# A change to a kernel

A Trainium2 kernel in Tile for eight cores. Each change is traced through the code before it is run; then its result is given, and at the end why.

## The inputs

From the reference program:

~~~python
kernel_name = 'mk_audio_tower_d1_tok_audfeat512_r4_f85d8a'
~~~

The reference program's inputs, by name, type and shape, before any split over the cores:

~~~text
x: bfloat16 [8, 375, 128]
L0_tok_W_z: bfloat16 [128, 128, 2]
L0_tok_b_z: bfloat16 [128]
L0_tok_W_f: bfloat16 [128, 128, 2]
L0_tok_b_f: bfloat16 [128]
L0_tok_W_o: bfloat16 [128, 128, 2]
L0_tok_b_o: bfloat16 [128]
L0_attn_pos_emb: bfloat16 [511, 128]
L0_attn_ln_w: bfloat16 [128]
L0_attn_ln_b: bfloat16 [128]
L0_attn_Wq: bfloat16 [128, 128]
L0_attn_bq: bfloat16 [128]
L0_attn_Wk: bfloat16 [128, 128]
L0_attn_bk: bfloat16 [128]
L0_attn_Wv: bfloat16 [128, 128]
L0_attn_bv: bfloat16 [128]
L0_attn_Wo: bfloat16 [128, 128]
L0_attn_bo: bfloat16 [128]
L0_attn_Wp: bfloat16 [128, 128]
L0_attn_pos_bias_u: bfloat16 [128]
L0_attn_pos_bias_v: bfloat16 [128]
L0_ffn_gate_w: bfloat16 [128, 16]
L0_ffn_routing_bias: bfloat16 [16]
L0_ffn_w1: bfloat16 [16, 128, 1365]
L0_ffn_w2: bfloat16 [16, 128, 1365]
L0_ffn_w3: bfloat16 [16, 1365, 128]
L0_ffn_sw1: bfloat16 [128, 1365]
L0_ffn_sw2: bfloat16 [128, 1365]
L0_ffn_sw3: bfloat16 [1365, 128]
~~~

## The kernel

This version passes the check below. Parts that the changes do not touch are left out, as marked.

~~~python
import numpy as np
from concourse import mybir
import concourse.bass as bass
from concourse import dve_ops
F32 = mybir.dt.float32
BF = mybir.dt.bfloat16
F16 = mybir.dt.float16
I32 = mybir.dt.int32
U32 = mybir.dt.uint32
ACT = mybir.ActivationFunctionType
ALU = mybir.AluOpType
AX = mybir.AxisListType
T = 374
H = 1365
HP = 1408
NCH = 11
NE = 16
EPS = 1e-5
TOK = [(0, 128), (128, 128), (256, 118)]
def input_shard_spec():
    return {"x": (("core_a", "core_b", "hbm"), None, None)}
def kernel(tc, ins, outs):
    nc = tc.nc
    out = outs[0]
    with tc.sbuf_pool(name="const", bufs=1) as cp, tc.sbuf_pool(name="wts", bufs=1) as wp:
        body(tc, nc, ins, out, cp, wp)
def body(tc, nc, ins, out, cp, wp):
    V, A, P, G = nc.vector, nc.scalar, nc.tensor, nc.gpsimd
    ldp = tc.sbuf_pool(name="ldp", bufs=1)
    lp = ldp.__enter__()
    xr = lp.tile([128, 3, 128], BF, name="xr")
    nc.sync.dma_start(out=xr[0:125], in_=ins["x"][0].rearrange("(c p) d -> p c d", p=125))
    wtok = lp.tile([128, 3, 256], BF, name="wtok")
    vr1 = lp.tile([3, 128], BF, name="vr1")
    vr2 = lp.tile([8, 128], BF, name="vr2")
    watt = lp.tile([128, 5, 128], BF, name="watt")
    pos = lp.tile([128, 4, 128], BF, name="pos")
    gwb = lp.tile([128, 16], BF, name="gwb")
    rbb = lp.tile([128, 16], BF, name="rbb")
    def ld_tok(eng, i, k):
        eng.dma_start(out=wtok[:, i, :], in_=ins["L0_tok_W_" + k][:, :, :].rearrange("h d k -> h (d k)"))
    def ld_att(eng, i, k):
        eng.dma_start(out=watt[:, i, :], in_=ins["L0_attn_" + k][:, :])
    def ld_vec(eng, dst, i, k):
        eng.dma_start(out=dst[i:i + 1, :], in_=ins[k][:].unsqueeze(0))
    ld_tok(A, 0, "z")
    ld_tok(nc.sync, 1, "f")
    ld_vec(A, vr1, 0, "L0_tok_b_z")
    ld_vec(nc.sync, vr1, 1, "L0_tok_b_f")
    dmo = A.dma_start(out=wtok[:, 2, :], in_=ins["L0_tok_W_o"][:, :, :].rearrange("h d k -> h (d k)"))
    with tc.issue_after(dmo.ins):
        A.preload_act_table_set("sigmoid_and_others")
    ld_vec(nc.sync, vr1, 2, "L0_tok_b_o")
    idf = cp.tile([128, 128], F32, name="idf")
    G.memset(idf[:], 1.0)
    G.affine_select(out=idf[:], in_=idf[:], pattern=[[-1, 128]], compare_op=ALU.is_equal, fill=0.0, base=0,
                    channel_multiplier=1)
    idb = cp.tile([128, 128], BF, name="idb")
    V.tensor_copy(idb[:], idf[:])
    idh = cp.tile([128, 128], F16, name="idh")
    idc = V.tensor_copy(idh[:], idf[:])
    mask = cp.tile([128, 8], F32, name="mask")
    G.memset(mask[:], 0.25)
    G.affine_select(out=mask[:], in_=mask[:], pattern=[[-16, 8]], compare_op=ALU.is_ge, fill=0.0, base=0,
                    channel_multiplier=1)
    G.affine_select(out=mask[:], in_=mask[:], pattern=[[16, 8]], compare_op=ALU.is_ge, fill=0.0, base=15,
                    channel_multiplier=-1)
    for i, k in enumerate(("ln_b", "bq", "bk", "pos_bias_u", "pos_bias_v", "ln_w", "bv", "bo")):
        ld_vec((nc.sync, G)[i % 2], vr2, i, "L0_attn_" + k)
    for i, k in enumerate(("Wq", "Wk", "Wv", "Wo", "Wp")):
        ld_att(nc.sync, i, k)
    nc.sync.dma_start(out=pos[:, 0:3, :], in_=ins["L0_attn_pos_emb"][0:384, :].rearrange("(c p) d -> p c d", p=128))
    nc.sync.dma_start(out=pos[0:127, 3, :], in_=ins["L0_attn_pos_emb"][384:511, :])
    G.dma_start(out=gwb[:], in_=ins["L0_ffn_gate_w"][:, :])
    G.dma_start(out=rbb[:], in_=ins["L0_ffn_routing_bias"][:].unsqueeze(0).to_broadcast([128, 16]))
    epc = cp.tile([128, 2], F32, name="epc")
    V.memset(epc[:, 0:1], EPS)
    V.memset(epc[:, 1:2], EPS * EPS)
    ones16 = cp.tile([128, 128], F16, name="ones16")
    V.memset(ones16[:], 1.0 / 128)
    onesd = cp.tile([128, 128], BF, name="onesd")
# ... lines 82 to 88 stand in the diff
        WB = pool.tile([128, n, HP], BF, name="W2" + tag)
        WC = pool.tile([128, n, NCH, 128], BF, name="W3" + tag)
        for w in (WA, WB):
            G.memset(w[:, :, H:HP], 0.0)
        G.memset(WC[64:128, :, 10, :], 0.0)
        res = {}
        for k, e in enumerate(experts):
            if e == NE:
                a, b, c = ins["L0_ffn_sw1"][:, :], ins["L0_ffn_sw2"][:, :], ins["L0_ffn_sw3"]
            else:
                a, b, c = ins["L0_ffn_w1"][e], ins["L0_ffn_w2"][e], ins["L0_ffn_w3"][e]
            nc.sync.dma_start(out=WA[:, k, 0:H], in_=a)
            nc.sync.dma_start(out=WB[:, k, 0:H], in_=b)
            nc.sync.dma_start(out=WC[:, k, 0:10, :].rearrange("p (c j) d -> p c (j d)", j=2),
                              in_=c[0:1280, :].rearrange("(c p j) d -> p c (j d)", p=128, j=2))
            nc.sync.dma_start(out=WC[0:85, k, 10, :], in_=c[1280:H, :])
            res[e] = (WA[:, k], WB[:, k], WC[:, k])
        return res
    h2T = cp.tile([128, T], F32, name="h2T")
# ... lines 108 to 113 stand in the diff
    rb = cp.tile([128, 16], F32, name="rb")
    with tc.sbuf_pool(name="att", bufs=1) as ap, tc.sbuf_pool(name="rot", bufs=3) as rp, \
            tc.sbuf_pool(name="scrp", bufs=5) as scr, tc.sbuf_pool(name="ptp", bufs=2) as ptp, \
            tc.psum_pool(name="psm", bufs=2) as pm, tc.psum_pool(name="pss", bufs=4) as pss, \
            tc.psum_pool(name="pst", bufs=2) as pst:
        QV = ap.tile([128, T * 32 + 32], F16, name="QV")
        qvz = QV[:].bitcast(F32)
        nz = (T * 32 + 32) // 2
        for a in range(0, nz, nz // 8 + 1):
            G.memset(qvz[:, a:min(nz, a + nz // 8 + 1)], 0.0)
        V4 = ap.tile([128, 3, 1152], F16, name="V4")
        with tc.issue_after(idc.ins):
            for c in range(3):
                V.memset(V4[:, c, :].bitcast(F32), 0.0)
        PP = ap.tile([128, 512], F16, name="PP")
        V.memset(PP[:, 510:512], 0.0)
        l16 = ap.tile([128, 384], F16, name="l16")
        V.memset(l16[:, T:384], 0.0)
        W = mkset(wp, [NE] + list(range(NEARLY)), "a")
        def bank(dt=F32):
            return pm.tile([128, 512 if dt == F32 else 1024], dt, name="mb", tag="mb")
        def banks(dt=F32):
            return pss.tile([128, 512 if dt == F32 else 1024], dt, name="ps", tag="ps")
        p = banks(BF)
        for c in range(3):
            P.transpose(p[:, c * 128:c * 128 + 125], xr[0:125, c, :], idb[0:125, 0:125])
        xT = ap.tile([128, 376], BF, name="xT")
        V.tensor_copy(xT[:, 0:375].rearrange("p (c t) -> p c t", c=3),
                      p[:, 0:384].rearrange("p (c t) -> p c t", c=3)[:, :, 0:125])
        p = banks(BF)
        P.transpose(p[:, 0:3], vr1[:], idb[0:3, 0:3])
        vc1 = ap.tile([128, 4], F32, name="vc1")
        V.tensor_copy(vc1[:, 0:3], p[:, 0:3])
        wtT = ap.tile([128, 6, 128], BF, name="wtT")
        gates = []
        for i, fn in enumerate((ACT.Tanh, ACT.Sigmoid, ACT.Sigmoid)):
            p = banks(BF)
            for k in range(2):
                P.transpose(p[:, k * 128:(k + 1) * 128], wtok[:, i, k::2], idb[:])
            if i == 1:
                A.activation(wtT[:, 2 * i:2 * i + 2, :].rearrange("p a b -> p (a b)"), p[:, 0:256], ACT.Copy)
            else:
                V.tensor_copy(wtT[:, 2 * i:2 * i + 2, :].rearrange("p a b -> p (a b)"), p[:, 0:256])
            p = bank()
            P.matmul(p[:, 0:T], lhsT=wtT[:, 2 * i, :], rhs=xT[:, 0:T], start=True, stop=False)
            P.matmul(p[:, 0:T], lhsT=wtT[:, 2 * i + 1, :], rhs=xT[:, 1:T + 1], start=False, stop=True)
            g = scr.tile([128, T], F32, name="scr", tag="scr")
            gact = A.activation(g[:], p[:, 0:T], fn, bias=vc1[:, i:i + 1])
            gates.append(g)
        z, f, o = gates
        with tc.issue_after(gact.ins):
            A.preload_act_table_set("natural_log_exp_and_others")
        zz = scr.tile([128, T], F32, name="scr", tag="scr")
        V.scalar_tensor_tensor(zz[:], f[:], 1.0, z[:], op0=ALU.subtract, op1=ALU.mult)
        cst = scr.tile([128, T], F32, name="scr", tag="scr")
        V.tensor_tensor_scan(cst[:], f[:], zz[:], 0.0, ALU.mult, ALU.subtract)
# ... lines 170 to 173 left out
        p = banks()
        P.matmul(p[:, 0:T], lhsT=ones16[:], rhs=h16[:], start=True, stop=True)
# ... lines 176 to 178 left out
        A.activation(sq[:], hc[:], ACT.Square, scale=64.0)
        p = banks()
        P.matmul(p[:, 0:T], lhsT=ones16[:], rhs=sq[:], start=True, stop=True)
        s1 = scr.tile([128, T], F32, name="scr", tag="scr")
        A.activation(s1[:], p[:, 0:T], ACT.Ln, scale=(1.0 + EPS) / 4096, bias=epc[:, 1:2])
        A.activation(s1[:], s1[:], ACT.Exp, scale=-0.5)
        rs1 = scr.tile([128, T], F32, name="scr", tag="scr")
        A.activation(rs1[:], p[:, 0:T], ACT.Ln, scale=1.0 / 4096, bias=epc[:, 0:1])
        A.activation(rs1[:], rs1[:], ACT.Exp, scale=-0.5)
        p = bank(BF)
        P.transpose(p[:, 0:8], vr2[:], idb[0:8, 0:8])
# ... lines 190 to 193 left out
        _, bq, bk, bu, bv_, lnw, bval, bo = [vc[:, i:i + 1] for i in range(8)]
        p = bank(BF)
        for i in range(5):
            P.transpose(p[:, i * 128:(i + 1) * 128], watt[:, i, :], idb[:])
        waT = ap.tile([128, 5, 128], BF, name="waT")
        A.activation(waT[:].rearrange("p a b -> p (a b)"), p[:, 0:640], ACT.Copy)
        p = bank(BF)
        for c in range(4):
            n = 128 if c < 3 else 127
            P.transpose(p[:, c * 128:c * 128 + n], pos[0:n, c, :], idb[0:n, 0:n])
        posT = ap.tile([128, 512], BF, name="posT")
        A.activation(posT[:, 0:511], p[:, 0:511], ACT.Copy)
        p = bank()
        P.matmul(p[:, 0:511], lhsT=waT[:, 4, :], rhs=posT[:, 0:511], start=True, stop=True)
        A.activation(PP[:, 0:511], p[:, 0:511], ACT.Copy)
        p = bank()
        for i in range(3):
            P.matmul(p[:, i:i + 1], lhsT=waT[:, i, :], rhs=lnbb[:], start=True, stop=True)
# ... lines 212 to 218 left out
        V.tensor_scalar(maskb[:], mask[:], vb[:, 4:5], None, op0=ALU.mult)
# ... lines 220 to 222 left out
        p = bank()
        P.matmul(p[:, 0:1], lhsT=waT[:, 3, :], rhs=bvh[:, 0:1], start=True, stop=False)
        P.matmul(p[:, 0:1], lhsT=waT[:, 3, :], rhs=bvh[:, 1:2], start=False, stop=True)
        boe = ap.tile([128, 1], F32, name="boe")
        V.tensor_add(boe[:], p[:, 0:1], bo)
        V.scalar_tensor_tensor(l16[:, 0:T], hc[:], lnw, s1[:], op0=ALU.mult, op1=ALU.mult)
        pq = banks()
        P.matmul(pq[:, 0:T], lhsT=waT[:, 0, :], rhs=l16[:, 0:T], start=True, stop=True)
        pk = banks()
        P.matmul(pk[:, 0:T], lhsT=waT[:, 1, :], rhs=l16[:, 0:T], start=True, stop=True)
        pv = banks()
        for c in range(3):
            P.matmul(pv[:, 128 * c:128 * c + 128], lhsT=l16[:, 128 * c:128 * c + 128], rhs=waT[:, 2, :], start=True,
# ... lines 236 to 240 left out
        for a, n in ((0, 192), (192, T - 192)):
            V.tensor_scalar(qu[:, a:a + n], pq[:, a:a + n], vb[:, 3:4], None, op0=ALU.add)
            for h in range(8):
                A.activation(QVb[:, a:a + n, 24 + h], pq[:, a:a + n], ACT.Identity, scale=mask[:, h:h + 1],
                             bias=maskb[:, h:h + 1])
            for h in range(8):
                V.tensor_scalar(QU[:, a:a + n, h], qu[:, a:a + n], mask[:, h:h + 1], None, op0=ALU.mult)
            if a == 0:
                V.tensor_scalar(K16[:], pk[:, 0:T], vb[:, 1:2], None, op0=ALU.add)
        A.activation(V4[:].rearrange("p c (h w) -> p c h w", w=144)[:, :, :, 0:16],
                     pv[:, 0:384].rearrange("p (c h w) -> p c h w", c=3, h=8), ACT.Copy)
        xab = ap.tile([128, T], F32, name="xab")
        G.tensor_mul(xab[:], hc[:], rs1[:])
        G.tensor_add(xab[:], xab[:], hT[:])
        G.tensor_scalar(xab[:], xab[:], boe[:], None, op0=ALU.add)
        pmn = bank()
        P.matmul(pmn[:, 0:T], lhsT=ones32[:], rhs=xab[:], start=True, stop=True)
        xac = ap.tile([128, T], F32, name="xac")
        V.tensor_sub(xac[:], xab[:], pmn[:, 0:T])
        wm = ap.tile([128, 1], F32, name="wm")
        V.tensor_reduce(wm[:], waT[:, 3, :], AX.X, ALU.add)
        wcf = ap.tile([128, 128], F32, name="wcf")
        V.tensor_scalar(wm[:], wm[:], 1.0 / 128, None, op0=ALU.mult)
        V.tensor_scalar(wcf[:], waT[:, 3, :], wm[:], None, op0=ALU.subtract)
        wch = ap.tile([128, 2, 128], F16, name="wch")
        V.tensor_copy(wch[:, 0, :], wcf[:])
        V.tensor_sub(wch[:, 1, :], wcf[:], wch[:, 0, :])
        V.tensor_copy(gw[:], gwb[:])
        V.tensor_copy(rb[:], rbb[:])
        O16 = ap.tile([128, T], F16, name="O16")
        PS, NM, PR, SM, PNs, PTT, PTB = {}, {}, {}, {}, {}, {}, {}
        def dims(t):
            nq = min(16, T - 16 * t)
            return nq, nq * 8
        def scores(t):
            q0 = 16 * t
            nq, m = dims(t)
            PS[t] = ps = banks()
            groups = [(g, min(4, nq - 4 * g)) for g in range(4) if nq > 4 * g]
            for s in range(4):
                for g, w in groups:
                    if s >= w:
                        continue
                    i = q0 + 4 * g + s
                    nm = min(T, i + 139)
                    o_ = ps[32 * g:32 * g + 8 * w]
                    P.matmul(o_[:, 0:nm], lhsT=QV[:, i * 32 + 24 - 8 * s: i * 32 + 24 - 8 * s + 8 * w],
                             rhs=PP[:, 373 - i:373 - i + nm], start=s == 0, stop=False,
                             tile_position=(0, 32 * g), skip_group_check=True)
                for g, w in groups:
                    if s >= w:
                        continue
                    i = q0 + 4 * g + s
                    nm = min(T, i + 139)
                    if nm < T:
                        j = (i + 1) * 32 + 24 - 8 * s
                        P.matmul(ps[32 * g:32 * g + 8 * w, nm:T], lhsT=QV[:, j:j + 8 * w],
                                 rhs=PP[:, 0:T - nm], start=False, stop=False,
                                 tile_position=(0, 32 * g), skip_group_check=True)
            for g, w in groups:
                i0 = q0 + 4 * g
                P.matmul(ps[32 * g:32 * g + 8 * w, 0:T], lhsT=QU[:, i0:i0 + w, :].rearrange("p a b -> p (a b)"),
                         rhs=K16[:], start=False, stop=True, skip_group_check=True, tile_position=(0, 32 * g))
        def rowmax(t):
            nq, m = dims(t)
            NM[t] = rp.tile([128, 1], F32, name="nmx")
            V.tensor_reduce(NM[t][0:m], PS[t][0:m, 0:T], AX.X, ALU.max, negate=True)
        def expo(t):
# ... lines 309 to 315 stand in the diff
            V.reciprocal(rc[0:m], SM[t][0:m])
            PNs[t] = rp.tile([128, T], F16, name="PN")
            V.tensor_scalar(PNs[t][0:m], PR[t][0:m], rc[0:m], None, op0=ALU.mult)
        def transp(t):
            nq, m = dims(t)
            PTT[t] = pt = pst.tile([128, 3, 128], F16, name="pt")
            for c, (t0, n) in enumerate(TOK):
                P.transpose(pt[0:n, c, 0:m], PNs[t][0:m, t0:t0 + n], idh[0:m, 0:m])
        def copyt(t):
            nq, m = dims(t)
            if t % 8 == 0:
                PTB[t // 8] = ptp.tile([128, 3, 8, 128], F16, name="PT")
            PT = PTB[t // 8]
            ql = 16 * (t % 8)
            src = PTT.pop(t)[:, :, 0:m].rearrange("p c (i h) -> p c h i", h=8)
            if t % 2 == 0:
                V.tensor_copy(PT[:, 0:2, :, ql:ql + nq], src[:, 0:2])
                V.tensor_copy(PT[0:118, 2, :, ql:ql + nq], src[0:118, 2])
            else:
                A.activation(PT[:, 0:2, :, ql:ql + nq], src[:, 0:2], ACT.Copy)
                A.activation(PT[0:118, 2, :, ql:ql + nq], src[0:118, 2], ACT.Copy)
        AVG = {7: (0, 128, 0), 15: (128, 128, 0), 19: (256, 64, 0), 23: (320, 54, 64)}
        def av(t):
            t0, n, po_ = AVG[t]
            pa = bank()
            for h in range(8):
                for c, (k0, kn) in enumerate(TOK):
# ... lines 343 to 349 stand in the diff
                    scores(t)
                if 0 <= t - 2 < 24:
                    transp(t - 2)
                if t - 4 in AVG:
# ... lines 354 to 390 stand in the diff
    nc.gpsimd.memset(tri[:], 1.0)
    nc.gpsimd.affine_select(out=tri[:], in_=tri[:], pattern=[[1, 128]], compare_op=ALU.is_ge, fill=0.0, base=0,
                            channel_multiplier=-1)
    onesb = cp.tile([128, 128], BF, name="onesb")
    nc.vector.memset(onesb[:], 1.0)
    one16 = cp.tile([128, 16], F32, name="one16")
    nc.vector.memset(one16[:], 1.0)
    io1 = cp.tile([128, 384], F16, name="io1")
# ... lines 399 to 522 stand in the diff
            for eng, R in ((P, RT), (A, RA), (V, RV)):
                R[e] = eng.shape_register(e % 4)
                eng.move_shape([R[e]], [[(1, nv[e])]])
        def onehot(e, c):
            if c == 0:
# ... lines 528 to 551 stand in the diff
            SQ[k] = rp4.tile([128, 384], BF, name="s")
            A.activation(S(SQ[k][:, 0:T], RA[e]), S(PAq.pop(k)[:, 0:T], RA[e]), ACT.Silu)
        def mmb(k):
            e, c = divmod(k, NCH)
            PBq[k] = bankb()
            P.matmul(S(PBq[k][:, 0:T], RT[e]), lhsT=W[e][1][:, csl(c)], rhs=S(X[e][:, 0:T], RT[e]), start=True, stop=True)
        def mult(k):
            e, c = divmod(k, NCH)
            if c == 0:
                HB[e] = rp.tile([128, 12, 384], BF, name="h", tag="h")
            V.custom_op(dve_ops.TENSOR_MUL_SAT, out=S(HB[e][:, c, 0:T], RV[e]), in0=S(PBq.pop(k)[:, 0:T], RV[e]),
                        in1=S(SQ.pop(k)[:, 0:T], RV[e]), s0=3e38, s1=-3e38)
        def mmy(e, c):
            if c == 0:
                PYq[e] = pY.tile([128, 512], F32, name="py", tag="py")
            P.matmul(S(PYq[e][:, 0:T], RT[e]), lhsT=W[e][2][:, c, :], rhs=S(HB[e][:, c, 0:T], RT[e]), start=c == 0,
                     stop=c == NCH - 1)
        def evacy(e):
            A.activation(S(ys[:, e % 2, 0:T], RA[e]), S(PYq.pop(e)[:, 0:T], RA[e]), ACT.Copy)
            nc.gpsimd.tensor_copy(YT[:, bass.ds(ov[e], T)], ys[:, e % 2, 0:T])
        YSTEP = {9: (0, 1), 10: (2,), 11: (3, 4), 12: (5,), 13: (6, 7), 14: (8,), 15: (9,), 16: (10,)}
        SKEW = 2
        pend = {}
        with tc.manual_schedule(engines={ET.PE, ET.Activation, ET.DVE}):
            shapes(0)
# ... lines 577 to 583 stand in the diff
            last = NE * NCH
            for k in range(last + 9):
                e, c = divmod(k, NCH)
                if k < last:
                    mma(k)
                    silu(k)
                if 0 <= k - SKEW < last:
                    mmb(k - SKEW)
                    mult(k - SKEW)
                for st, cs in YSTEP.items():
                    if (k - st) % NCH == 0 and 0 <= (k - st) // NCH < NE:
                        for cc in cs:
                            mmy((k - st) // NCH, cc)
                if (k - 17) % NCH == 0 and 0 <= (k - 17) // NCH < NE:
                    evacy((k - 17) // NCH)
                if e + 1 < NE:
                    if c == 2:
# ... lines 601 to 629 stand in the diff
            for m in range(4):
                nc.tensor.transpose(p[:, 128 * m:128 * m + 128], YT[:, 512 * q + 128 * m:512 * q + 128 * m + 128], idb[:])
            nc.scalar.activation(Yt[:, 4 * q:4 * q + 4, :].rearrange("p a b -> p (a b)"), p[:, 0:512], ACT.Copy)
        mine = fp.tile([128, 3, 128], BF, name="mine")
        for c in range(3):
# ... lines 635 to 641 stand in the diff
    every = fp.tile([128, 8, 3, 128], BF, name="every")
    with tc.collective(replica_groups=[list(range(8))], shared_outs=[every[:]], sems=1) as cc:
        (recv,) = cc.sems
        cc.remote_dma_broadcast_einops(every[:].rearrange("p r c d -> p r (c d)"), mine[:].rearrange("p c d -> p (c d)"),
                                       remote_sem=recv, repeat="R p f -> S p R f")
        cc.wait_inc(recv, 16, acquire=[every[:]])
    ev = every[:].rearrange("p r c d -> p r (c d)")
    nc.sync.dma_start(out=out[:, 0:372, :].rearrange("r (p c) d -> p r (c d)", c=3), in_=ev[0:124])
    nc.scalar.dma_start(out=out[:, 372:374, :].rearrange("r c d -> r (c d)").unsqueeze(0), in_=ev[124:125, :, 0:256])
~~~

## The check

Each version is built for the chip and then run in the instruction-level simulator with its race detector on. The run must end, and the outputs must be finite and agree with the reference within bounds. A version can fail by a data race, a semaphore race, a deadlock, NaN or inf, wrong values, a read of memory that it has not written, or a refusal by the build. The simulator fills memory that was never written with NaN and refuses most reads of bytes that still belong to an earlier tile. Tile gives a tile its slot at its first write; tiles of one tag take their slots in the order in which the code first writes them, while other ready work may be reordered; a deadlock over slots is found when the kernel is built.

## Change 1, to the kernel above

~~~diff
--- before.py
+++ after.py
@@ -82,7 +82,7 @@
     V.memset(onesd[:], 1.0 / 128)
     ones32 = cp.tile([128, 128], F32, name="ones32")
     V.memset(ones32[:], 1.0 / 128)
-    NEARLY = 13
+    NEARLY = 12
     def mkset(pool, experts, tag):
         n = len(experts)
         WA = pool.tile([128, n, HP], BF, name="W1" + tag)
@@ -108,6 +108,11 @@
     hc2 = cp.tile([128, 384], F32, name="hc2")
     yb = cp.tile([128, 384], BF, name="yb")
     rst = cp.tile([128, 4], F32, name="rst")
+    ssq = cp.tile([128, 4], F32, name="ssq")
+    ytok = cp.tile([128, 3, 128], BF, name="ytok")
+    hS = cp.tile([128, 12, 384], BF, name="hS")
+    K = ffn_consts(nc, cp)
+    chz, gl, top, idx, gm = (K[k] for k in ("chz", "g", "top", "idx", "gm"))
     V.memset(hc2[:, T:384], 0.0)
     V.memset(yb[:, T:384], 0.0)
     gw = cp.tile([128, 16], F32, name="gw")
@@ -309,7 +314,7 @@
             nq, m = dims(t)
             PR[t] = rp.tile([128, T], F16, name="P")
             SM[t] = rp.tile([128, 1], F32, name="sm")
-            A.activation(PR[t][0:m], PS.pop(t)[0:m, 0:T], ACT.Exp, bias=NM[t][0:m], accum_out=SM[t][0:m])
+            return A.activation(PR[t][0:m], PS.pop(t)[0:m, 0:T], ACT.Exp, bias=NM[t][0:m], accum_out=SM[t][0:m])
         def norm(t):
             nq, m = dims(t)
             rc = rp.tile([128, 1], F32, name="rc")
@@ -343,7 +348,40 @@
                     P.matmul(pa[:, 0:n], lhsT=V4[0:kn, c, 128 * h:128 * h + 128],
                              rhs=PTB[t // 8][0:kn, c, h, po_:po_ + n], start=(h == 0 and c == 0), stop=(h == 7 and c == 2))
             V.tensor_copy(O16[:, t0:t0 + n], pa[:, 0:n])
+        LN = {}
+        mhalf = ap.tile([128, 1], F32, name="mhalf")
+        G.memset(mhalf[:], -0.5)
+        def l1(c):
+            t0, n = TOK[c]
+            p = bank()
+            P.matmul(p[:, 0:n], lhsT=wch[:, 0, :], rhs=O16[:, t0:t0 + n], start=True, stop=False)
+            P.matmul(p[:, 0:n], lhsT=wch[:, 1, :], rhs=O16[:, t0:t0 + n], start=False, stop=True)
+            V.tensor_add(hc2[:, t0:t0 + n], p[:, 0:n], xac[:, t0:t0 + n])
+        def l2(c):
+            LN[c] = pt = bank()
+            P.transpose(pt[:, 0:128], hc2[:, 128 * c:128 * c + 128], idf[:])
+            P.matmul(pt[:, 128:144], lhsT=hc2[:, 128 * c:128 * c + 128], rhs=gw[:], start=True, stop=True)
+            junk = rp.tile([128, 128], F32, name="junk")
+            A.activation(junk[:], pt[:, 0:128], ACT.Square, accum_out=ssq[:, c:c + 1])
+            G.tensor_scalar(ssq[:, c:c + 1], ssq[:, c:c + 1], 1.0 / 128, EPS, op0=ALU.mult, op1=ALU.add)
+            G.tensor_tensor(rst[:, c:c + 1], ssq[:, c:c + 1], mhalf[:], op=ALU.pow)
+        def l3(c):
+            pt = LN.pop(c)
+            V.scalar_tensor_tensor(gl[:, c, 0:16], pt[:, 128:144], rst[:, c:c + 1], rb[:], op0=ALU.mult, op1=ALU.add)
+            V.max(top[:, c, :], gl[:, c, 0:16])
+            V.tensor_scalar(ytok[:, c, :], pt[:, 0:128], rst[:, c:c + 1], None, op0=ALU.mult)
+            V.tensor_copy(K["tpr"][:, c, 0:4], top[:, c, 0:4])
+            V.match_replace(gm[:, c, :], K["tpr"][:, c, :], gl[:, c, :], -3e38)
+            n = TOK[c][1]
+            V.tensor_tensor(chz[0:n, 2 + c, :], gl[0:n, c, 0:16], gm[0:n, c, 0:16], op=ALU.not_equal)
+            V.max_index(idx[:, c, :], top[:, c, :], gl[:, c, 0:16])
+        def l4(c):
+            t0, n = TOK[c]
+            p = bank(BF)
+            P.transpose(p[:, 0:128], ytok[:, c, :], idb[:])
+            V.tensor_copy(yb[:, t0:t0 + n], p[:, 0:n])
         ET = mybir.EngineType
+        STG = {12: (l1, 0), 13: (l2, 0), 14: (l3, 0), 15: (l4, 0), 20: (l1, 1), 21: (l2, 1), 22: (l3, 1), 23: (l4, 1)}
         with tc.manual_schedule(engines={ET.PE, ET.Activation, ET.DVE}):
             for t in range(24 + 4):
                 if t < 24:
@@ -354,37 +392,63 @@
                     av(t - 4)
                 if t < 24:
                     rowmax(t)
-                    expo(t)
+                    lexp = expo(t)
                 if 0 <= t - 1 < 24:
                     norm(t - 1)
                 if 0 <= t - 2 < 24:
                     copyt(t - 2)
-        p = bank()
-        P.matmul(p[:, 0:T], lhsT=wch[:, 0, :], rhs=O16[:], start=True, stop=False)
-        P.matmul(p[:, 0:T], lhsT=wch[:, 1, :], rhs=O16[:], start=False, stop=True)
-        V.tensor_add(hc2[:, 0:T], p[:, 0:T], xac[:])
-        sqb = ap.tile([128, 384], BF, name="sqb")
-        V.memset(sqb[:, T:384], 1.0)
-        A.activation(sqb[:, 0:T], hc2[:, 0:T], ACT.Square)
-        pvt = banks()
-        for c in range(3):
-            P.matmul(pvt[:, c:c + 1], lhsT=sqb[:, 128 * c:128 * c + 128], rhs=onesd[:, 0:1], start=True, stop=True)
-        A.activation(rst[:, 0:3], pvt[:, 0:3], ACT.Ln, bias=epc[:, 0:1])
-        A.activation(rst[:, 0:3], rst[:, 0:3], ACT.Exp, scale=-0.5)
-        pvf = banks()
-        P.matmul(pvf[:, 0:T], lhsT=onesd[:], rhs=sqb[:, 0:T], start=True, stop=True)
-        rs2 = scr.tile([128, T], F32, name="scr", tag="scr")
-        A.activation(rs2[:], pvf[:, 0:T], ACT.Ln, bias=epc[:, 0:1])
-        lact = A.activation(rs2[:], rs2[:], ACT.Exp, scale=-0.5)
-        with tc.issue_after(lact.ins):
-            A.preload_act_table_set("silu_and_others")
-        V.tensor_mul(yb[:, 0:T], hc2[:, 0:T], rs2[:])
+                if t in STG:
+                    STG[t][0](STG[t][1])
+        l1(2)
+        l2(2)
+        l3(2)
+        R = routing(tc, nc, cp, K, banks)
+        l4(2)
         p = bank()
         P.matmul(p[:, 0:T], lhsT=waT[:, 3, :], rhs=O16[:], start=True, stop=True)
         V.tensor_add(h2T[:], p[:, 0:T], xab[:])
+        with tc.issue_after(lexp.ins):
+            A.preload_act_table_set("silu_and_others")
+            w1, w2, _ = W[NE]
+            for t0, n in ((0, 256), (256, T - 256)):
+                for c in range(NCH):
+                    pa = banks()
+                    P.matmul(pa[:, 0:n], lhsT=w1[:, csl(c)], rhs=yb[:, t0:t0 + n], start=True, stop=True)
+                    pb = banks()
+                    P.matmul(pb[:, 0:n], lhsT=w2[:, csl(c)], rhs=yb[:, t0:t0 + n], start=True, stop=True)
+                    sl = rp.tile([128, 256], BF, name="sl")
+                    A.activation(sl[:, 0:n], pa[:, 0:n], ACT.Silu)
+                    V.tensor_mul(hS[:, c, t0:t0 + n], sl[:, 0:n], pb[:, 0:n])
     ldp.__exit__(None, None, None)
-    K = ffn_consts(nc, cp)
-    ffn_sparse(tc, nc, ins, out, cp, mkset, W, NEARLY, h2T, hc2, rst, yb, idf, idb, gw, rb, K)
+    ffn_sparse(tc, nc, ins, out, cp, mkset, W, NEARLY, h2T, ytok, hS, idf, idb, K, R)
+def routing(tc, nc, cp, K, banks):
+    V, P = nc.vector, nc.tensor
+    tri, onesb, chz = K["tri"], K["onesb"], K["chz"]
+    ET = mybir.EngineType
+    pc = banks()
+    for c in range(3):
+        P.matmul(pc[:, 0:16], lhsT=onesb[:], rhs=chz[:, 2 + c, :], start=c == 0, stop=c == 2)
+    pcu = banks()
+    for k, (w, b) in enumerate(((tri, 2), (onesb, 1), (onesb, 0))):
+        P.matmul(pcu[:, 0:48], lhsT=w[:], rhs=chz[:, b:b + 3, :].rearrange("p a b -> p (a b)"), start=k == 0, stop=k == 2)
+    cf = cp.tile([128, 16], F32, name="cf")
+    V.tensor_copy(cf[:], pc[:, 0:16])
+    regs = cp.tile([1, 32], I32, name="regs")
+    V.tensor_scalar(regs[:, 0:16], cf[0:1], 1.0, None, op0=ALU.max)
+    posm = cp.tile([128, 3, 16], F32, name="posm")
+    V.tensor_mul(posm[:], pcu[:, 0:48].rearrange("p (a b) -> p a b", b=16), chz[:, 2:5, :])
+    incl = cp.tile([128, 16], F32, name="incl")
+    V.tensor_tensor_scan(incl[:], K["one16"][:], cf[:], 0.0, ALU.mult, ALU.add)
+    off = cp.tile([128, 16], F32, name="off")
+    V.tensor_sub(off[:], incl[:], cf[:])
+    V.tensor_copy(regs[:, 16:32], off[0:1])
+    why = "a count of ones in a column of a 374-row 0/1 matrix, or a prefix sum of such counts that total 1496"
+    _, nv = nc.values_load_multi_w_load_instructions(
+        regs[0:1, 0:16], engines=[ET.PE, ET.Activation, ET.DVE], min_val=1, max_val=T,
+        skip_runtime_bounds_check_because=why)
+    _, ov = nc.values_load_multi_w_load_instructions(
+        regs[0:1, 16:32], engines=[ET.Pool], min_val=0, max_val=1496, skip_runtime_bounds_check_because=why)
+    return dict(posm=posm, off=off, nv=nv, ov=ov)
 def ffn_consts(nc, cp):
     K = {}
     tri = cp.tile([128, 128], BF, name="tri")
@@ -399,124 +463,100 @@
     nc.gpsimd.iota(io1[:], pattern=[[1, 384]], base=1, channel_multiplier=0, allow_small_or_imprecise_dtypes=True)
     io3 = cp.tile([128, 3, 128], F16, name="io3")
     nc.gpsimd.iota(io3[:], pattern=[[1, 3], [3, 128]], base=1, channel_multiplier=0, allow_small_or_imprecise_dtypes=True)
-    ios = cp.tile([128, 12], F32, name="ios")
-    nc.gpsimd.iota(ios[:], pattern=[[128, 12]], base=0, channel_multiplier=1, allow_small_or_imprecise_dtypes=True)
     chz = cp.tile([128, 5, 16], BF, name="chz")
     nc.vector.memset(chz[:], 0.0)
     g = cp.tile([128, 3, 20], F32, name="g")
     nc.vector.memset(g[:], 3e38)
-    TW = cp.tile([128, 3, 128], BF, name="TW")
-    nc.vector.memset(TW[:], 0.0)
+    top = cp.tile([128, 3, 8], F32, name="top")
+    tpr = cp.tile([128, 3, 8], F32, name="tpr")
+    nc.vector.memset(tpr[:], 3e38)
+    idx = cp.tile([128, 3, 8], U32, name="idx")
+    gm = cp.tile([128, 3, 20], F32, name="gm")
     tki = cp.tile([128, 3, 2], I32, name="tki")
     nc.gpsimd.iota(tki[:, :, 0], pattern=[[128, 3]], base=0, channel_multiplier=1)
     nc.vector.tensor_scalar(tki[:, :, 1], tki[:, :, 0], 1, None, op0=ALU.bitwise_and)
     nc.vector.tensor_scalar(tki[:, :, 0], tki[:, :, 0], 1, None, op0=ALU.logical_shift_right)
-    nc.vector.tensor_copy(TW[:, :, 0:2], tki[:])
-    return dict(tri=tri, onesb=onesb, one16=one16, io1=io1, io3=io3, ios=ios, chz=chz, g=g, TW=TW)
+    tkf = cp.tile([128, 3, 2], F32, name="tkf")
+    nc.vector.tensor_copy(tkf[:], tki[:])
+    io16 = cp.tile([128, 16], F32, name="io16")
+    nc.gpsimd.iota(io16[:], pattern=[[1, 16]], base=0, channel_multiplier=0, allow_small_or_imprecise_dtypes=True)
+    padc = cp.tile([128, 3, 4], F32, name="padc")
+    nc.gpsimd.memset(padc[:], -1.0)
+    nc.gpsimd.affine_select(out=padc[:], in_=padc[:], pattern=[[-128, 3], [0, 4]], compare_op=ALU.is_ge, fill=8191.0,
+                            base=T - 1, channel_multiplier=-1)
+    return dict(tri=tri, onesb=onesb, one16=one16, io1=io1, io3=io3, chz=chz, g=g, top=top, tpr=tpr, idx=idx, gm=gm,
+                tkf=tkf, io16=io16, padc=padc)
 def S(ap, r):
     return ap.shape_from_register(r)
 def csl(c):
     return slice((c // 2) * 256 + c % 2, (c // 2 + 1) * 256, 2) if c < 10 else slice(1280, HP)
-def ffn_sparse(tc, nc, ins, out, cp, mkset, W, NEARLY, h2T, hc2, rst, yb, idf, idb, gw, rb, K):
-    tri, onesb, io1, ios, chz, g, TW = (K[k] for k in ("tri", "onesb", "io1", "ios", "chz", "g", "TW"))
+def ffn_sparse(tc, nc, ins, out, cp, mkset, W, NEARLY, h2T, ytok, hS, idf, idb, K, R):
+    io1, top, tkf = K["io1"], K["top"], K["tkf"]
+    posm, off, nv, ov = R["posm"], R["off"], R["nv"], R["ov"]
     ET = mybir.EngineType
     with tc.sbuf_pool(name="ffn", bufs=1) as fp, tc.sbuf_pool(name="frot", bufs=2) as rp, \
-            tc.sbuf_pool(name="frot4", bufs=4) as rp4, tc.psum_pool(name="fpa", bufs=3) as pA, \
-            tc.psum_pool(name="fpb", bufs=3) as pB, tc.psum_pool(name="fpx", bufs=1) as pX, \
-            tc.psum_pool(name="fpy", bufs=1) as pY:
+            tc.sbuf_pool(name="frot4", bufs=4) as rp4, tc.psum_pool(name="fpa", bufs=4) as pA, \
+            tc.psum_pool(name="fpb", bufs=3) as pB, tc.psum_pool(name="fpy", bufs=1) as pY:
         W.update(mkset(fp, list(range(NEARLY, NE)), "b"))
         YT = fp.tile([128, 1880], BF, name="YT")
-        nc.gpsimd.memset(YT[:], 0.0)
-        TWp = fp.tile([32, 1880], BF, name="TWp")
-        nc.gpsimd.memset(TWp[:], 0.0)
+        nc.gpsimd.memset(YT[:].bitcast(F32), 0.0)
         ys = fp.tile([128, 2, 384], BF, name="ys")
-        nc.gpsimd.memset(ys[:], 0.0)
-        tws = fp.tile([32, 2, 384], BF, name="tws")
-        nc.gpsimd.memset(tws[:], 0.0)
+        nc.gpsimd.memset(ys[:].rearrange("p a b -> p (a b)").bitcast(F32), 0.0)
+        def banka(dt=F32):
+            return pA.tile([128, 512 if dt == F32 else 1024], dt, name="pa", tag="pa")
         def bankb(dt=F32):
             return pB.tile([128, 512 if dt == F32 else 1024], dt, name="pb", tag="pb")
-        pg = bankb()
-        for c in range(3):
-            nc.tensor.matmul(pg[:, 16 * c:16 * c + 16], lhsT=hc2[:, 128 * c:128 * c + 128], rhs=gw[:], start=True,
-                             stop=True)
-        pyt = bankb(BF)
-        for c in range(3):
-            nc.tensor.transpose(pyt[:, 128 * c:128 * c + 128], yb[:, 128 * c:128 * c + 128], idb[:])
-        ytok = fp.tile([128, 3, 128], BF, name="ytok")
-        nc.scalar.activation(ytok[:].rearrange("p a b -> p (a b)"), pyt[:, 0:384], ACT.Copy)
-        for c in range(3):
-            nc.vector.scalar_tensor_tensor(g[:, c, 0:16], pg[:, 16 * c:16 * c + 16], rst[:, c:c + 1], rb[:], op0=ALU.mult,
-                                           op1=ALU.add)
-        top = fp.tile([128, 3, 8], F32, name="top")
-        for c in range(3):
-            nc.vector.max(top[:, c, :], g[:, c, 0:16])
-        nc.vector.memset(top[:, :, 4:8], 3e38)
-        gm = fp.tile([128, 3, 20], F32, name="gm")
-        for c in range(3):
-            nc.vector.match_replace(gm[:, c, :], top[:, c, :], g[:, c, :], -3e38)
-        nc.vector.tensor_tensor(chz[:, 2:4, :], g[:, 0:2, 0:16], gm[:, 0:2, 0:16], op=ALU.not_equal)
-        nc.vector.tensor_tensor(chz[0:118, 4, :], g[0:118, 2, 0:16], gm[0:118, 2, 0:16], op=ALU.not_equal)
-        pc = bankb()
-        nc.tensor.matmul(pc[:, 0:16], lhsT=onesb[:], rhs=chz[:, 2, :], start=True, stop=False)
-        nc.tensor.matmul(pc[:, 0:16], lhsT=onesb[:], rhs=chz[:, 3, :], start=False, stop=False)
-        nc.tensor.matmul(pc[:, 0:16], lhsT=onesb[:], rhs=chz[:, 4, :], start=False, stop=True)
-        pcu = bankb()
-        nc.tensor.matmul(pcu[:, 0:48], lhsT=tri[:], rhs=chz[:, 2:5, :].rearrange("p a b -> p (a b)"), start=True, stop=False)
-        nc.tensor.matmul(pcu[:, 0:48], lhsT=onesb[:], rhs=chz[:, 1:4, :].rearrange("p a b -> p (a b)"), start=False, stop=False)
-        nc.tensor.matmul(pcu[:, 0:48], lhsT=onesb[:], rhs=chz[:, 0:3, :].rearrange("p a b -> p (a b)"), start=False, stop=True)
-        cf = fp.tile([128, 16], F32, name="cf")
-        nc.vector.tensor_copy(cf[:], pc[:, 0:16])
-        regs = fp.tile([1, 32], I32, name="regs")
-        nc.vector.tensor_scalar(regs[:, 0:16], cf[0:1], 1.0, None, op0=ALU.max)
-        posm = fp.tile([128, 3, 16], F32, name="posm")
-        nc.vector.tensor_mul(posm[:], pcu[:, 0:48].rearrange("p (a b) -> p a b", b=16), chz[:, 2:5, :])
-        incl = fp.tile([128, 16], F32, name="incl")
-        nc.vector.tensor_tensor_scan(incl[:], K["one16"][:], cf[:], 0.0, ALU.mult, ALU.add)
-        off = fp.tile([128, 16], F32, name="off")
-        nc.vector.tensor_sub(off[:], incl[:], cf[:])
-        nc.vector.tensor_copy(regs[:, 16:32], off[0:1])
-        why = "a count of ones in a column of a 374-row 0/1 matrix, or a prefix sum of such counts that total 1496"
-        _, nv = nc.values_load_multi_w_load_instructions(
-            regs[0:1, 0:16], engines=[ET.PE, ET.Activation, ET.DVE], min_val=1, max_val=T,
-            skip_runtime_bounds_check_because=why)
-        _, ov = nc.values_load_multi_w_load_instructions(
-            regs[0:1, 16:32], engines=[ET.Pool], min_val=0, max_val=1496, skip_runtime_bounds_check_because=why)
-        gs = fp.tile([128, 3, 16], F32, name="gs")
-        nc.vector.tensor_sub(gs[:], g[:, :, 0:16], top[:, :, 0:1].to_broadcast([128, 3, 16]))
-        th = fp.tile([128, 3, 16], F32, name="th")
-        nc.scalar.activation(th[:], gs[:], ACT.Tanh, scale=0.5)
-        ex = fp.tile([128, 3, 16], F32, name="ex")
+        w3 = W[NE][2]
+        py = pY.tile([128, 512], F32, name="py", tag="py")
+        for c in range(NCH):
+            nc.tensor.matmul(py[:, 0:T], lhsT=w3[:, c, :], rhs=hS[:, c, 0:T], start=c == 0, stop=c == NCH - 1)
+        accT = fp.tile([128, 384], F32, name="accT")
+        nc.vector.memset(accT[:, T:384], 0.0)
+        nc.vector.tensor_add(accT[:, 0:T], py[:, 0:T], h2T[:])
+        th = fp.tile([128, 3, 4], F32, name="th")
+        nc.vector.tensor_sub(th[:], top[:, :, 0:4], top[:, :, 0:1].to_broadcast([128, 3, 4]))
+        nc.scalar.activation(th[:], th[:], ACT.Tanh, scale=0.5)
+        ex = fp.tile([128, 3, 4], F32, name="ex")
         nc.vector.tensor_scalar(ex[:], th[:], -1.0, 1.0, op0=ALU.mult, op1=ALU.add)
         nc.vector.reciprocal(ex[:], ex[:])
         nc.vector.scalar_tensor_tensor(ex[:], th[:], 1.0, ex[:], op0=ALU.add, op1=ALU.mult)
-        nc.vector.tensor_mul(ex[:], ex[:], chz[:, 2:5, :])
         sm = fp.tile([128, 3], F32, name="gsm")
         nc.vector.tensor_reduce(sm[:], ex[:], AX.X, ALU.add)
-        nc.vector.tensor_scalar(sm[:], sm[:], 1e-30, None, op0=ALU.max)
         nc.vector.reciprocal(sm[:], sm[:])
-        nc.vector.tensor_mul(TW[:, :, 2:18], ex[:], sm[:].unsqueeze(2).to_broadcast([128, 3, 16]))
-        sel = fp.tile([128, 12, 16], F32, name="sel")
-        sel2 = fp.tile([128, 12, 16], F32, name="sel2")
-        iob = ios[:].unsqueeze(2).to_broadcast([128, 12, 16])
-        nc.vector.tensor_tensor(sel[:], iob, off[:].unsqueeze(1).to_broadcast([128, 12, 16]), op=ALU.is_ge)
-        nc.vector.tensor_tensor(sel2[:], iob, incl[:].unsqueeze(1).to_broadcast([128, 12, 16]), op=ALU.is_lt)
-        nc.gpsimd.tensor_mul(sel[:], sel[:], sel2[:])
-        h = rp.tile([128, 12, 384], BF, name="h", tag="h")
-        w1, w2, w3 = W[NE]
-        for c in range(NCH):
-            pa = pA.tile([128, 512], F32, name="pa", tag="pa")
-            pb = bankb()
-            nc.tensor.matmul(pa[:, 0:T], lhsT=w1[:, csl(c)], rhs=yb[:, 0:T], start=True, stop=True)
-            nc.tensor.matmul(pb[:, 0:T], lhsT=w2[:, csl(c)], rhs=yb[:, 0:T], start=True, stop=True)
-            s = rp4.tile([128, 384], BF, name="s")
-            nc.scalar.activation(s[:, 0:T], pa[:, 0:T], ACT.Silu)
-            nc.vector.tensor_mul(h[:, c, 0:T], s[:, 0:T], pb[:, 0:T])
-        py = pY.tile([128, 512], F32, name="py", tag="py")
-        for c in range(NCH):
-            nc.tensor.matmul(py[:, 0:T], lhsT=w3[:, c, :], rhs=h[:, c, 0:T], start=c == 0, stop=c == NCH - 1)
-        accT = fp.tile([128, 384], F32, name="accT")
-        nc.vector.memset(accT[:, T:384], 0.0)
-        nc.vector.tensor_add(accT[:, 0:T], py[:, 0:T], h2T[:])
+        nc.vector.tensor_mul(ex[:], ex[:], sm[:].unsqueeze(2).to_broadcast([128, 3, 4]))
+        idf4 = fp.tile([128, 3, 4], F32, name="idf4")
+        nc.vector.tensor_copy(idf4[:], K["idx"][:, :, 0:4])
+        slp = fp.tile([128, 3, 16], F32, name="slp")
+        nc.vector.tensor_add(slp[:], posm[:], off[:].unsqueeze(1).to_broadcast([128, 3, 16]))
+        eq = fp.tile([128, 12, 16], F32, name="eq")
+        nc.vector.tensor_tensor(eq[:], K["io16"][:].unsqueeze(1).to_broadcast([128, 12, 16]),
+                                idf4[:].rearrange("p a b -> p (a b)").unsqueeze(2).to_broadcast([128, 12, 16]),
+                                op=ALU.is_equal)
+        for c in range(3):
+            nc.gpsimd.tensor_mul(eq[:, 4 * c:4 * c + 4, :], eq[:, 4 * c:4 * c + 4, :],
+                                 slp[:, c, :].unsqueeze(1).to_broadcast([128, 4, 16]))
+        slot = fp.tile([128, 12], F32, name="slot")
+        nc.vector.tensor_reduce(slot[:], eq[:], AX.X, ALU.add)
+        sli = fp.tile([128, 12], I32, name="sli")
+        nc.vector.tensor_add(sli[:], slot[:], K["padc"][:].rearrange("p a b -> p (a b)"))
+        pmi = fp.tile([128, 2, 12], I32, name="pmi")
+        nc.vector.tensor_scalar(pmi[:, 0, :], sli[:], 127, None, op0=ALU.bitwise_and)
+        nc.vector.tensor_scalar(pmi[:, 1, :], sli[:], 7, None, op0=ALU.logical_shift_right)
+        pmf = fp.tile([128, 2, 12], F32, name="pmf")
+        nc.vector.tensor_copy(pmf[:], pmi[:])
+        nc.vector.tensor_scalar(pmf[:, 0, :], pmf[:, 0, :], 1.0, None, op0=ALU.add)
+        Ah = fp.tile([128, 12, 128], BF, name="Ah")
+        for j in range(12):
+            nc.gpsimd.tensor_scalar(Ah[:, j, :], io1[:, 0:128], pmf[:, 0, j:j + 1], None, op0=ALU.is_equal)
+        Mh = fp.tile([128, 12, 12], F32, name="Mh")
+        nc.vector.tensor_tensor(Mh[:], K["io16"][:, 0:12].unsqueeze(1).to_broadcast([128, 12, 12]),
+                                pmf[:, 1, :].unsqueeze(2).to_broadcast([128, 12, 12]), op=ALU.is_equal)
+        Bh = fp.tile([128, 3, 4, 3, 12], BF, name="Bh")
+        for c in range(3):
+            mc = Mh[:, 4 * c:4 * c + 4, :]
+            for v in range(2):
+                nc.gpsimd.tensor_scalar(Bh[:, c, :, v, :], mc, tkf[:, c, v:v + 1], None, op0=ALU.mult)
+            nc.gpsimd.tensor_mul(Bh[:, c, :, 2, :], mc, ex[:, c, :].unsqueeze(2).to_broadcast([128, 4, 12]))
         V, A, P = nc.vector, nc.scalar, nc.tensor
         X, OH, RT, RA, RV, HB, PAq, PBq, SQ, PYq = {}, {}, {}, {}, {}, {}, {}, {}, {}, {}
         def shapes(e):
@@ -528,24 +568,30 @@
                 OH[e] = rp.tile([128, 3, 384], BF, name="oh")
             V.tensor_scalar(S(OH[e][:, c, 0:T], RV[e]), S(io1[:, 0:T], RV[e]), posm[:, c, e:e + 1], None, op0=ALU.is_equal)
         def gatherx(e):
-            px = pX.tile([128, 512], F32, name="px", tag="px")
+            px = banka()
             for c in range(3):
                 P.matmul(S(px[:, 0:T], RT[e]), lhsT=ytok[:, c, :], rhs=S(OH[e][:, c, 0:T], RT[e]), start=c == 0, stop=c == 2)
             X[e] = rp.tile([128, 384], BF, name="X")
             return px
         def evacx(e, px):
             A.activation(S(X[e][:, 0:T], RA[e]), S(px[:, 0:T], RA[e]), ACT.Copy)
-        def gathertw(e):
-            ptw = pX.tile([128, 512], F32, name="px", tag="px")
-            for c in range(3):
-                P.matmul(S(ptw[:, 0:T], RT[e]), lhsT=TW[:, c, :], rhs=S(OH[e][:, c, 0:T], RT[e]), start=c == 0, stop=c == 2)
-            return ptw
-        def evactw(e, ptw):
-            A.activation(S(tws[:, e % 2, 0:T], RA[e]), S(ptw[0:32, 0:T], RA[e]), ACT.Copy)
-            nc.gpsimd.tensor_copy(TWp[:, bass.ds(ov[e], T)], tws[:, e % 2, 0:T])
+        tw = fp.tile([128, 3, 12], F32, name="tw")
+        tok = fp.tile([128, 12], F32, name="tok")
+        def slotmm():
+            PYq["tw"] = p = banka()
+            for j in range(12):
+                P.matmul(p[:, 0:36], lhsT=Ah[:, j, :], rhs=Bh[:, j // 4, j % 4, :, :].rearrange("p a b -> p (a b)"),
+                         start=j == 0, stop=j == 11)
+        def slotev():
+            V.tensor_copy(tw[:].rearrange("p a b -> p (a b)"), PYq.pop("tw")[:, 0:36])
+            V.scalar_tensor_tensor(tok[:], tw[:, 0, :], 2.0, tw[:, 1, :], op0=ALU.mult, op1=ALU.add)
+            V.tensor_scalar(tok[:], tok[:], 1.0, None, op0=ALU.add)
+            for m in range(12):
+                nc.gpsimd.tensor_scalar(hS[:, m, :], K["io3"][:].rearrange("p a b -> p (a b)"), tok[:, m:m + 1],
+                                        tw[:, 2, m:m + 1], op0=ALU.is_equal, op1=ALU.mult)
         def mma(k):
             e, c = divmod(k, NCH)
-            PAq[k] = pA.tile([128, 512], F32, name="pa", tag="pa")
+            PAq[k] = banka()
             P.matmul(S(PAq[k][:, 0:T], RT[e]), lhsT=W[e][0][:, csl(c)], rhs=S(X[e][:, 0:T], RT[e]), start=True, stop=True)
         def silu(k):
             e, c = divmod(k, NCH)
@@ -577,7 +623,6 @@
             for c in range(3):
                 onehot(0, c)
             evacx(0, gatherx(0))
-            evactw(0, gathertw(0))
             shapes(1)
             for c in range(3):
                 onehot(1, c)
@@ -601,29 +646,15 @@
                         pend[0] = gatherx(e + 1)
                     elif c == 3:
                         evacx(e + 1, pend.pop(0))
-                    elif c == 5:
-                        pend[1] = gathertw(e + 1)
-                    elif c == 6:
-                        evactw(e + 1, pend.pop(1))
+                if k == 3 * NCH + 6:
+                    slotmm()
+                if k == 4 * NCH:
+                    slotev()
                 if e + 2 < NE:
                     if c == 5:
                         shapes(e + 2)
                     if 7 <= c <= 9:
                         onehot(e + 2, c - 7)
-        pt = pX.tile([128, 1024], BF, name="px", tag="px")
-        for m in range(12):
-            nc.tensor.transpose(pt[:, 32 * m:32 * m + 32], TWp[:, 128 * m:128 * m + 128], idb[0:32, 0:32])
-        twt = fp.tile([128, 12, 32], F32, name="twt")
-        nc.vector.tensor_copy(twt[:].rearrange("p a b -> p (a b)"), pt[:, 0:384])
-        tok = fp.tile([128, 12], F32, name="tok")
-        nc.vector.scalar_tensor_tensor(tok[:], twt[:, :, 0], 2.0, twt[:, :, 1], op0=ALU.mult, op1=ALU.add)
-        nc.vector.tensor_scalar(tok[:], tok[:], 1.0, None, op0=ALU.add)
-        nc.vector.tensor_mul(sel[:], sel[:], twt[:, :, 2:18])
-        wv = fp.tile([128, 12], F32, name="wv")
-        nc.vector.tensor_reduce(wv[:], sel[:], AX.X, ALU.add)
-        G = rp.tile([128, 12, 384], BF, name="h", tag="h")
-        for m in range(12):
-            nc.vector.tensor_scalar(G[:, m, :], K["io3"][:].rearrange("p a b -> p (a b)"), tok[:, m:m + 1], wv[:, m:m + 1], op0=ALU.is_equal, op1=ALU.mult)
         Yt = fp.tile([128, 12, 128], BF, name="Yt")
         for q in range(3):
             p = bankb(BF)
@@ -635,7 +666,7 @@
             po = bankb()
             nc.tensor.matmul(po[:, 0:128], lhsT=accT[:, c::3], rhs=idf[:], start=True, stop=False)
             for m in range(12):
-                nc.tensor.matmul(po[:, 0:128], lhsT=G[:, m, 128 * c:128 * c + 128], rhs=Yt[:, m, :], start=False, stop=m == 11)
+                nc.tensor.matmul(po[:, 0:128], lhsT=hS[:, m, 128 * c:128 * c + 128], rhs=Yt[:, m, :], start=False, stop=m == 11)
             nc.vector.tensor_copy(mine[:, c, :], po[:, 0:128])
         gather(tc, nc, out, fp, mine)
 def gather(tc, nc, out, fp, mine):
~~~

### Trace

1. Hunks in order.
 - NEARLY goes 13→12, so set "a" holds 13 experts and set "b" holds 4.
 - New `cp` tiles are `ssq`, `ytok` and `hS`, and `ffn_consts` is called earlier.
 - `expo` now returns its instruction.
 - `l1`..`l4` run LayerNorm and gating per token block inside the attention loop, on tag "mb" and new tags "junk" and `mhalf`.
 - The tail of attention becomes l1/l2/l3(2), `routing`, l4(2), `h2T`, then the shared expert's w1/w2 into `hS` through "ps" banks and a new tag "sl".
 - `routing` puts `cf`, `regs`, `posm`, `incl` and `off` in `cp`.
 - `ffn_consts` drops `ios` and `TW` and gains `top`, `tpr`, `idx`, `gm`, `tkf`, `io16` and `padc`.
 - `ffn_sparse` drops the `TWp`/`tws` gather and builds `Ah`, `Mh`, `Bh`, `tw` and `tok`; pools are fpa 4, fpb 3, fpy 1. `G` becomes `hS`.

2. PSUM banks. Attention has pm 2 + pss 4 + pst 2 = 8. The FFN has 4+3+1 = 8, where before it was 3+3+1+1. `banka` and `bankb` tiles are 2 KiB in either dtype. Eight banks fit.

3. Does a block read O16 too early? `av` runs at t=11, 19, 23, 27 for columns 0:128, 128:256, 256:320, 320:374. `l1(0)` is at t=12, `l1(1)` at t=20, and `l1(2)` after the loop. Each follows the `V.tensor_copy(O16...)` it needs, and `l2` reads `hc2` one trip later. For c=2 it reads columns 256:384, whose tail comes from `V.memset(hc2[:, T:384], 0.0)`.

4. Do "mb" slots lock up? At t=13 `l2(0)` takes one bank, and `l3(0)` at t=14 frees it. `l2(1)` at t=21 is read at t=22, before `av` at t=23. `l4(1)` at t=23 takes a bank after `pa`. With two slots, no more than one is held across a trip; the PE, ACT and DVE order is consistent.

5. In `l2` the transpose and then a `start=True` matmul share one bank. The second flag clears status bits of that bank and not data, as the Trainium skill's PSUM page states, and neither group accumulates further, so `pt[:, 0:128]` survives.

6. GpSimd in `l2` reads only `ssq` and `mhalf`, both SBUF. Whether its `tensor_tensor` takes `ALU.pow` the Trainium skill does not say; no printed line decides it.

7. Gating. `tpr` is 3e38 with columns 0:4 overwritten by the top four; the 3e38 entries match only the four pad columns 16:20 of `g`. `chz[0:n, 2 + c, :]` stops at row 118 for c=2, and rows beyond stay zero. `idx` is written by `max_index` before `idf4` copies it.

8. Slots. `posm` is 1-based and `padc` adds -1, or 8191 where 373-128c-p < 0. For pad rows the slot is 8191, so `>> 7` gives 63, which matches no `io16[:, 0:12]`. A valid slot 0..1495 gives 0..11. Then `tw` sums one-hot products, and `tok` = 2·(id>>1)+(id&1)+1 matches `io3`. Unused slots get weight 0. The halves are at most 186 and exact in bf16.

9. `hS` is reused: `py` reads it before the expert loop, `slotev` at k=44 overwrites it, and the final matmuls read it. All go through one tile whose accesses Tile tracks, so order is kept.

10. Is there SBUF space in the FFN phase? The second phase is printed in full, so it can be added. Each expert is WA 2816 + WB 2816 + WC 2816 = 8448 B, and 13+4 = 17 experts take 143616 B whatever NEARLY is.

11. `cp`:
 - idf 512, idb 256, idh 256, mask 32, epc 8, ones16 256, onesd 256, ones32 512: 2088.
 - h2T 1496, hc2 1536, yb 768, rst 16, ssq 16, ytok 768, hS 9216, gw 64, rb 64: 13944.
 - tri 256, onesb 256, one16 64, io1 768, io3 768, chz 160, g 240, top/tpr/idx 288, gm 240, tki/tkf 48, io16 64, padc 48: 3200.
 - cf, regs, posm, incl, off: 512.
 - Total 19744.

12. `fp` besides weights: YT 3760, ys 1536, accT 1536; th, ex, gsm, idf4, slp, eq, slot, sli, pmi, pmf 1404; Ah 3072, Mh 576, Bh 864; tw and tok 192; Yt 3072, mine 768, every 6144. Total 22924.

13. `frot`: h 9216 + oh 2304 + X 768 = 12288, times 2 = 24576. `frot4`: 768·4 = 3072. Sum: 143616+19744+22924+24576+3072 = 213932 B, before padding of small tiles.

14. The Trainium skill's SBUF page leaves 224−16 KiB, about 208 KiB = 212992 B. The sum is about 940 B over. The same count for the version before: `cp` 9384, weights 143616, other `fp` 27484, rotating 27648, in all 208132, which fits. So the passing code agrees with the limit, and the growth of 5800 B (mainly `hS`, no longer sharing the "h" slots, and `Ah`, less `TWp` and the rest) crosses it.

15. Attention phase: wp falls by 8448, while `cp` grows by 10360 and `rp` by (512+512)·3 = 3072; `sqb` leaves 768 and `mhalf` adds 4. The net is about +4220 B. Visible tiles there: cp 19744, wp 109824, lp 5184, att 42088, rp 7596, scr 7480, ptp 12288 = 204204, plus hidden ones such as `QU` (374·8·2 = 5984 if F16), `K16` and `qu`. That comes near the limit too, but left-out lines decide it.

16. Weighing: dataflow, banks and ordering close on quoted lines. The certain-looking fault is space: the FFN pools with `cp` and `wp` need 213932 B per partition against about 212992. The build would meet this before any run. The remaining doubt is the exact usable size and whether slots of finished tiles are reclaimed. The forecast is a refusal for lack of space.

Verdict before the run: the build refuses it (chance of passing: 36 in 100).

### Result

The version was refused by the build.

~~~text
ValueError: Not enough space for pool "ptp" with 12 kb per partition, max_allocated=0 in MemoryType.SB. There was 7.8125 kb per partition left
Pool allocated at kernel.py:143
~~~

## Trying a fix

Pool "ptp" holds two `PT` tiles of 6144 B, 12 KiB; the message leaves 7.8125 KiB, so the attention phase is 4288 B over. The change adds 10360 B to `cp`, mostly `hS`, and 3072 B for `junk` and `sl`. `sqb` and one early expert return 9216 B; with `mhalf` and likely 32-byte padding the net growth is those 4288 B. A second early expert, `NEARLY = 11`, returns 8448 B and keeps the new dataflow. It cannot help the FFN phase, where all 17 experts are resident and step 13 counts 213932 B against about 208 KiB. There `G` has left tag "h", so slice 11 of both `HB` slots is unused: 1536 B. `Ah` is last read by `slotmm`, and `Yt` has its shape and dtype, so sharing it returns 3072 B.

~~~diff
--- before.py
+++ after.py
@@ -83,5 +83,5 @@
     ones32 = cp.tile([128, 128], F32, name="ones32")
     V.memset(ones32[:], 1.0 / 128)
-    NEARLY = 12
+    NEARLY = 11
     def mkset(pool, experts, tag):
         n = len(experts)
@@ -605,5 +605,5 @@
             e, c = divmod(k, NCH)
             if c == 0:
-                HB[e] = rp.tile([128, 12, 384], BF, name="h", tag="h")
+                HB[e] = rp.tile([128, NCH, 384], BF, name="h", tag="h")
             V.custom_op(dve_ops.TENSOR_MUL_SAT, out=S(HB[e][:, c, 0:T], RV[e]), in0=S(PBq.pop(k)[:, 0:T], RV[e]),
                         in1=S(SQ.pop(k)[:, 0:T], RV[e]), s0=3e38, s1=-3e38)
@@ -656,5 +656,5 @@
                     if 7 <= c <= 9:
                         onehot(e + 2, c - 7)
-        Yt = fp.tile([128, 12, 128], BF, name="Yt")
+        Yt = Ah
         for q in range(3):
             p = bankb(BF)
~~~

The attention phase gains 8448 B where 4288 are missing, so "ptp" fits. The FFN count falls to 209324 B, about 3.6 KB under 208 KiB before padding. Expert 11 comes from set "b", needed only at k=121. The writes through `Yt` wait for the reads of `Ah`, far earlier. The main risk is a fault that the refusal hid, such as `ALU.pow` on GpSimd, a race or a precision bound; space looks closed. Chance of passing: 77 in 100.

The patched version passed the check.

The run confirms that the patched version fits and passes in the simulator; it was not run on a chip. The patch cures the refusal at "ptp". It gives up one more early expert load, and `Yt` now waits for the last reads of `Ah`. The FFN shortage was never reported, and the `HB` saving alone brings its unpadded count to 212396 B, so sharing `Ah` is not proven necessary.

## Why change 1 failed

Each pool has to fit in the space left per partition beside the pools still open, so a tile put in `cp` counts in the attention phase and in the FFN phase alike. Before the change `G` and the shared expert's `h` took slots of tag "h", which exists only in the FFN phase, and `ytok` and the routing tiles lay in `fp`, which also belongs to that phase. Moved to `cp`, `hS` adds 9216 B, `ytok` 768 B and the five routing tiles 512 B; `ssq` adds 16 B, and the tiles of `ffn_consts` shrink by 152 B, from 3352 B to 3200 B. By the padded count the attention pools then fitted with nothing to spare.

On a chip. The build refuses this version, so no program exists and nothing reaches a chip.

The trace in hindsight. The forecast of a refusal was right, but its leading cause was not the one met: step 16 put "the FFN pools" first, while the build stopped at an attention pool.

Step 15 held the real place. Its "+4220 B" is the count without padding; padding each tile to 32 bytes makes it 4288 B, exactly the shortfall in the message. The growth could be counted from printed lines, but the room left before the change could not, so the step was right to leave that verdict to left-out lines such as `QU`.

Step 8 is false where it says "the slot is 8191, so `>> 7` gives 63". `slp` adds `off`, so pad rows hold 8191 to 9687, giving 63 to 75; still none matches 0 to 11.

The FFN overrun of step 14 recounts as about 940 B and was never reached. The patched version takes 4608 B off that count. The doubt about GpSimd `pow` in step 6 is settled for this check: the patched version keeps that line, builds and passes.

To carry over. When a change moves tiles into an outer pool that lives through every phase, add up each phase's SBUF with padding, the earliest phase first, and set the growth against the room that was left and what any shrunk or removed tiles free.
